# A change to a kernel

A Trainium2 kernel in raw Bass. Each change is traced through the code before it is run; then its result is given, and at the end why.

## The inputs

From the reference program:

~~~python
kernel_name = 'mk_adaln_d2_jaxref_r8_508d01'
~~~

The reference program's inputs, by name, type and shape:

~~~text
L0_attn_x: float32 [32, 256, 128]
L0_attn_Wq: float32 [128, 128]
L0_attn_bq: float32 [128]
L0_attn_Wk: float32 [128, 128]
L0_attn_bk: float32 [128]
L0_attn_Wv: float32 [128, 128]
L0_attn_bv: float32 [128]
L0_attn_Wo: float32 [128, 128]
L0_attn_bo: float32 [128]
L0_attn_slopes: float32 [16]
L0_ffn_router_weight: float32 [128, 16]
L0_ffn_gate_up_proj: float32 [16, 128, 128]
L0_ffn_gate_up_proj_bias: float32 [16, 128]
L0_ffn_down_proj: float32 [16, 64, 128]
L0_ffn_down_proj_bias: float32 [16, 128]
L0_c: float32 [32, 128]
L0_wmod: float32 [128, 768]
L1_attn_W_query: float32 [16, 128, 8]
L1_attn_W_key: float32 [16, 128, 8]
L1_attn_W_val: float32 [16, 128, 8]
L1_attn_W_out: float32 [16, 8, 128]
L1_ffn_router_w: float32 [16, 128]
L1_ffn_Wg: float32 [16, 128, 64]
L1_ffn_Wu: float32 [16, 128, 64]
L1_ffn_Wd: float32 [16, 64, 128]
L1_ffn_Sg: float32 [128, 256]
L1_ffn_Su: float32 [128, 256]
L1_ffn_Sd: float32 [256, 128]
L1_ffn_shared_gate_w: float32 [128, 1]
L1_c: float32 [32, 128]
L1_wmod: float32 [128, 768]
~~~

## The kernel

This version passes the check below. Parts that the changes do not touch are left out, as marked.

~~~python
from contextlib import ExitStack
import numpy as np
import concourse.bass as bass
from concourse import mybir
F32 = mybir.dt.float32
BF16 = mybir.dt.bfloat16
U32 = mybir.dt.uint32
I32 = mybir.dt.int32
ALU = mybir.AluOpType
ACT = mybir.ActivationFunctionType
AX_X = mybir.AxisListType.X
P = 128
B = 32
S = 256
TT = S // P
D = 128
H = 16
DH = D // H
E = 16
# ... lines 20 to 26 left out
UNITS = 2 * B
SCALE = float(DH) ** -0.5
# ... lines 29 to 35 stand in the diff
UNIT_AT = [sum(SIZES[:g]) for g in range(NG + 1)]
BLOCKS = [size * S * 2 // P + E for size in SIZES]
NB = max(BLOCKS)
# ... lines 39 to 48 stand in the diff
    def __init__(self, no):
        self.no = no
        self.layer = 0 if no < B else 1
        self.par = no % 2
        self.tri = no % 3
        self.batch = no - B * self.layer
        self.group = max(g for g in range(NG) if UNIT_AT[g] <= no)
        self.slot = no - UNIT_AT[self.group]
        self.last = no + 1 == UNIT_AT[self.group + 1]
    def count(self, per, c):
        return self.no * per + c
    def count1(self, per, c):
        return (self.no - B) * per + c
    def has(self, back):
        return self.no >= back
class Quad:
    def __init__(self, no):
        self.no = no
# ... lines 67 to 73 stand in the diff
        self.nth = (no - first) // LANES
        start = self.tail and self.nth == 0
        self.before = first - 1 if start else no - LANES if self.tail else no - 1
        self.before_bank = first - 2 + min(self.lane, 1) if start else no - LANES if self.tail else no - 2
        self.blk = self.bank = self.lane if self.tail else self.par
    def count1(self, c):
        return self.no - PIECE_AT[SECOND] + c
def at(step, after):
    n, k = divmod(step - after, H)
    return Unit(n) if k == 0 and 0 <= n < UNITS else None
def head_at(step, after):
    n, k = divmod(step - after, H)
    return (Unit(n), k) if 0 <= n < UNITS else (None, None)
END = (UNITS - 1) * H
# ... lines 88 to 104 stand in the diff
assert len(QUAD) == PIECE_AT[NG] and len(SCATTER) == len(GATHER) == 4 * UNITS and len(COMBINE) == UNITS
STEPS = max(COMBINE) + 8
# ... lines 107 to 115 stand in the diff
JOBS = {0: [("av0", 32, 0)], 1: [("sh1", 81, 0)], 2: [("o_t1", 50, 0)], 4: [("av1", 36, 0)],
# ... lines 117 to 123 left out
def build(nc, io, out):
    with ExitStack() as ctx:
        def sb(name, shape, dt=F32):
            return ctx.enter_context(nc.sbuf_tensor(name, shape, dt))
        def sem(name):
            return ctx.enter_context(nc.semaphore(name))
# ... lines 130 to 169 left out
        slopes = sb("slopes", [H, 1])
        ln_st = [sb(f"ln_st{i}", [P, TT, 6]) for i in range(2)]
# ... lines 172 to 177 stand in the diff
        qk_rest = sb("qk_rest", [P, 2 * S])
        qk_part = sb("qk_part", [P, 3, 2 * S], BF16)
        q_stk = [sb(f"q_stk{i}", [P, H // 2, S], BF16) for i in range(3)]
        k_stk = [sb(f"k_stk{i}", [P, H // 2, S], BF16) for i in range(3)]
        v_ext = [sb(f"v_ext{i}", [P, TT, H, VW]) for i in range(2)]
# ... lines 183 to 191 left out
        mod_in = [sb(f"mod_in{i}", [P, 3 * D]) for i in range(2)]
        h2_mid = sb("h2_mid", [P, TT, D])
        h2_row = [sb(f"h2_row{i}", [P, TT, D]) for i in range(10)]
# ... lines 195 to 201 stand in the diff
        sh_gate = sb("sh_gate", [P, TT])
        hot = [sb(f"hot{i}", [P, G, TT, 2, E], BF16) for i in range(2)]
# ... lines 204 to 212 left out
        more, before = (hot_start[:, i * E:(i + 1) * E, :] for i in range(2))
        start_of = sb("start_of", [P, G * TT * 2])
        slot = [sb(f"slot{i}", [P, n * TT * 2], U32) for i, n in enumerate(SIZES)]
# ... lines 216 to 222 left out
        sh_out = sb("sh_out", [P, TT, D])
        gate_s = [sb(f"gate_s{i}", [P, D]) for i in range(2)]
# ... lines 225 to 230 stand in the diff
        h_blk_t = [sb("h_blk_t", [P, QB * P])[:], late[:, 0:512], late[:, 2048:2560]]
        act = [sb("act", [P, QB * P])[:], late[:, 512:1024], late[:, 2560:3072]]
        act_t = [sb("act_t", [P, QB * P])[:], late[:, 1024:1536], late[:, 3072:3584]]
# ... lines 234 to 251 left out
        row_dram = [dram(f"row_dram{l}", (B, 4 * D), F32) for l in range(2)]
# ... lines 253 to 257 left out
        slot_dram = [dram(f"slot_dram{i}", (NB * P, D), F32) for i in range(3)]
        y_dram = [dram(f"y_dram{i}", (NB * P, D), F32) for i in range(3)]
        first_loaded, x_first, rest_loaded, x_rest = sem("first_loaded"), sem("x_first"), sem("rest_loaded"), sem("x_rest")
        pool_const, pool_mask, dve_const = sem("pool_const"), sem("pool_mask"), sem("dve_const")
        c_tanh, c_silu = sem("c_tanh"), sem("c_silu")
        mod_mm, mod_ok = sem("mod_mm"), sem("mod_ok")
        row_ok, row_stored = sem("row_ok"), sem("row_stored")
        bias_ok, bias_stored, bias_back = sem("bias_ok"), sem("bias_stored"), sem("bias_back")
# ... lines 266 to 276 stand in the diff
        stk_loaded = [sem("stk_loaded0"), sem("stk_loaded1")]
        v_ok = sem("v_ok")
# ... lines 279 to 283 left out
        st_mm, exp_done = sem("st_mm"), sem("exp_done")
        av_mm, o_ok = sem("av_mm"), sem("o_ok")
# ... lines 286 to 288 left out
        mod_loaded = [sem("mod_loaded0"), sem("mod_loaded1")]
        h2_step, h2_ok = sem("h2_step"), sem("h2_ok")
        top_step, z_ok, sg_ok, top_tanh = sem("top_step"), sem("z_ok"), sem("sg_ok"), sem("top_tanh")
        w_ok = sem("w_ok")
        hot_ok, hot_summed, two_ok, seen_step = sem("hot_ok"), sem("hot_summed"), sem("two_ok"), sem("seen_step")
# ... lines 294 to 303 left out
        tail_stored = [sem(f"tail_stored{i}") for i in range(LANES)]
        sh_mm, sh_th_ok, sh_glu_ok, sh_act_ok = sem("sh_mm"), sem("sh_th_ok"), sem("sh_glu_ok"), sem("sh_act_ok")
# ... lines 306 to 318 stand in the diff
        def ctx_turn(u):
            return u.no + (AT["ctx_t"] - AT["h_t"]) // H + 1
# ... lines 321 to 330 left out
        def y_freed(q):
            if q.tail and q.nth:
# ... lines 333 to 338 stand in the diff
            sp.dma_start(c_t[0][:], io["c0"]).then_inc(first_loaded, 16)
# ... lines 340 to 343 left out
            for dst, name in ((wq[0], "wq0"), (wk[0], "wk0"), (bq, "bq"), (bk, "bk"), (slopes, "slopes")):
                sp.dma_start(dst[:], io[name]).then_inc(first_loaded, 16)
            sp.dma_start(b_in, io["b_gu"]).then_inc(rest_loaded, 16)
            for dst, name in ((wv[0], "wv0"), (wo[0], "wo0"), (bv, "bv"), (bo, "bo"), (wr[0], "wr0"), (c_t[1], "c1")):
                sp.dma_start(dst[:], io[name]).then_inc(rest_loaded, 16)
            sp.dma_start(wmod[1], io["wmod1"]).then_inc(rest_loaded, 16)
            for dst, name in ((wq[1], "wq1"), (wk[1], "wk1"), (wv[1], "wv1"), (wo[1], "wo1"), (wsgu, "wsgu"), (wsd, "wsd"),
                              (wgu[0], "wgu0"), (wd[0], "wd0"), (wgu[1], "wgu1"), (wd[1], "wd1")):
                sp.dma_start(dst[:], io[name]).then_inc(rest_loaded, 16)
# ... lines 353 to 394 left out
            def part_rows(u):
# ... lines 396 to 398 left out
                dst = part_dram[u.par]
# ... lines 400 to 438 left out
            for step in range(FIRST, STEPS):
# ... lines 440 to 456 left out
                q = quad_at(step, "store")
# ... lines 458 to 468 stand in the diff
                    if u.has(2):
                        sp.wait_ge(h2_step, u.count(4, -4))
                        sp.wait_ge(att_scaled, u.count(1, -1))
                    sp.dma_start(mod_in[u.par][:], row_dram[u.layer][u.batch:u.batch + 1, 0:3 * D]
                                 .broadcast_to([P, 3 * D])).then_inc(mod_loaded[u.par], 16)
                u = at(step, 76)
                if u and u.layer == 1:
                    if u.no >= B + 2:
# ... lines 477 to 484 stand in the diff
                                 .broadcast_to([P, D])).then_inc(gate_b_in[u.par], 16)
                u = done_at(step, 7)
                if u and u.layer == 1:
                    sp.wait_ge(y_added, u.no + 1)
                    sp.dma_start(out[u.batch].rearrange("(t p) d -> p t d", p=P), x[:, u.batch, :, :])\
                      .then_inc(out_stored, 16)
            sp.wait_ge(out_stored, 16 * B)
        @block.gpsimd
        def _(pool):
            pool.wait_ge(dve_const, 1)
# ... lines 495 to 506 left out
                               pattern=[[1, E], [-1, E]], channel_multiplier=0).then_inc(pool_const, 1)
# ... lines 508 to 517 stand in the diff
                    pool.wait_ge(rank_dn_mm, u.no)
                    pool.wait_ge(seen_step, u.no - u.group)
                if u.slot == 0:
# ... lines 521 to 527 left out
            def scatter(u, j):
                if j == 0:
                    if u.has(2):
# ... lines 531 to 537 stand in the diff
                    pool.wait_ge(h2_step, u.count(4, 4))
                i = u.slot * 2 * TT + j
                pool.indirect_dma_start(slot_dram[u.group % 3], bass.IndirectOffsetOnAxis(ap=slot[u.group][:, i:i + 1], axis=0),
                                        h2_row[u.no % len(h2_row)][:, j // 2, :], None).then_inc(scattered[u.par], 16)
            def gather(u, j):
                if j == 0:
                    if u.slot == 0:
                        if u.group < TAIL:
                            pool.wait_ge(y_stored[u.group % 2], stored(u.group, PIECES[u.group]))
                        else:
                            for lane in range(LANES):
# ... lines 549 to 562 stand in the diff
                u = at(step, 60)
                if u:
                    pool.wait_ge(att_scaled, u.count(1, 1))
                    pool.tensor_tensor(x[:, u.batch, :, :], x[:, u.batch, :, :], att_tmp[:], ALU.add).then_inc(att_added, 1)
                q = quad_at(step, "product")
                if q and q.layer == 0:
# ... lines 569 to 571 left out
                    pool.tensor_tensor(act[0].rearrange("p (j f) -> p j f", j=QB)[:, :, 0:F],
                                       th_sb[0].rearrange("p (j f) -> p j f", j=QB), u_sb[:], ALU.mult).then_inc(act0_ok, 1)
                u = at(step, -21)
                if u:
                    pool.wait_ge(qk_hi, u.count(1, 1))
                    pool.tensor_tensor(qk_rest[:], qk_f[:], qk_part[:, 0, :], ALU.subtract).then_inc(qk_r, 1)
                u = at(step, -18)
                if u:
                    pool.wait_ge(qk_mid, u.count(1, 1))
                    pool.tensor_tensor(qk_part[:, 2, :], qk_rest[:], qk_part[:, 1, :], ALU.subtract).then_inc(qk_lo, 1)
                u = at(step, 78)
# ... lines 583 to 589 stand in the diff
                                       .broadcast_to([P, TT, D]), ALU.mult).then_inc(y_scaled, 1)
                    pool.wait_ge(y_scaled, u.count(1, 1))
                    pool.tensor_tensor(x[:, u.batch, :, :], x[:, u.batch, :, :], y_two[:], ALU.add).then_inc(y_added, 1)
                u = at(step, 89)
                if u and u.layer == 1:
                    pool.wait_ge(sh_scaled, u.count1(2, 2))
                    pool.tensor_tensor(x[:, u.batch, :, :], x[:, u.batch, :, :], sh_out[:], ALU.add).then_inc(sh_added, 1)
# ... lines 597 to 603 left out
        def _(sc):
            sc.wait_ge(first_loaded, 16 * FIRST_LOADS)
            sc.activation(c_th[0][:], c_t[0][:], ACT.Tanh, scale=0.5).then_inc(c_tanh, 1)
            sc.activation(bq_s[:], bq[:], ACT.Copy, scale=SCALE).then_inc(c_tanh, 1)
            sc.wait_ge(c_tanh, 2)
            sc.wait_ge(mod_ok, 2)
# ... lines 610 to 626 stand in the diff
                    sc.wait_ge(mod_ok, 4)
                if u.has(3):
                    sc.wait_ge(mxt0_v_mm, u.no - 2)
                sc.activation(h_t[u.tri][:], ps_job[BANK["h_t"]][:, 0:S], ACT.Identity,
                              scale=mod[u.layer][:, 1, u.batch:u.batch + 1],
                              bias=mod[u.layer][:, 0, u.batch:u.batch + 1]).then_inc(h_ok, 1)
            def take_o(u, g):
                sc.wait_ge(av_mm, u.count(4, g + 1))
                if g == 0 and u.has(2):
                    sc.wait_ge(ot_mm, u.count(2, -2))
                sc.activation(o_sb[u.par][:, g, :], ps_job[BANK[f"av{g}"]][:, 0:S], ACT.Copy).then_inc(o_ok, 1)
            def take_qk(u):
# ... lines 639 to 642 left out
                if u.layer == 0:
                    sc.activation(qk_f[:, 0:S], b[:, 0:S], ACT.Identity, scale=SCALE, bias=bq_s[:]).then_inc(qk_ok, 1)
                    sc.activation(qk_f[:, S:2 * S], b[:, S:2 * S], ACT.Identity, bias=bk[:]).then_inc(qk_ok, 1)
# ... lines 646 to 655 left out
            def tanh_gate(q):
# ... lines 657 to 661 left out
                else:
                    sc.wait_ge(gu_mm, q.no + 1)
                    gate = ps_lane[q.bank][:].rearrange("p (j g f) -> p j g f", j=QB, g=2)[:, :, 0, :]
                    sc.activation(th_sb[q.lane].rearrange("p (j f) -> p j f", j=QB), gate, ACT.Tanh, scale=0.5).then_inc(th_ok, 1)
            def take_act(q):
# ... lines 667 to 669 left out
                sc.activation(act_t[q.lane], ps_lane[q.bank][:], ACT.Copy).then_inc(at_ok, 1)
            def take_y(q):
# ... lines 672 to 674 left out
                sc.activation(y_sb[q.lane], ps_lane[q.bank][:], ACT.Copy).then_inc(y_ok, 1)
            def tanh_shared(u, c):
                sc.wait_ge(sh_mm, u.count1(FC, c + 1))
                if u.no > B or c:
                    sc.wait_ge(sh_act_ok, u.count1(FC, c))
                sc.activation(sh_th[:], ps_job[BANK[f"sh{c}"]][:, 0:S], ACT.Tanh, scale=0.5).then_inc(sh_th_ok, 1)
# ... lines 681 to 688 stand in the diff
                    if k >= 8:
                        sc.wait_ge(av_mm, u.count(4, (k - 8) // 4 + 1))
                    elif u.has(1):
                        sc.wait_ge(av_mm, u.count(4, (k + 8) // 4 - 3))
# ... lines 693 to 705 left out
                    take_act(q)
# ... lines 707 to 712 stand in the diff
                u = at(step, AT["qk"])
# ... lines 714 to 716 left out
                if u:
# ... lines 718 to 720 left out
                    sc.activation(qk_part[:, 0, :], qk_f[:], ACT.Copy).then_inc(qk_hi, 1)
                u = at(step, -19)
                if u:
                    sc.wait_ge(qk_r, u.count(1, 1))
                    sc.activation(qk_part[:, 1, :], qk_rest[:], ACT.Copy).then_inc(qk_mid, 1)
# ... lines 726 to 730 left out
                if u:
# ... lines 732 to 736 left out
                    sc.activation(v_ext[u.par][:, :, :, 0:DH],
                                  ps_job[BANK["v"]][:, S:2 * S].rearrange("p (t h d) -> p t h d", t=TT, h=H),
                                  ACT.Copy).then_inc(v_ok, 1)
                u = at(step, AT["ctx_t"])
                if u:
                    sc.wait_ge(h_ctx_mm, ctx_turn(u))
                    if u.has(1):
                        sc.wait_ge(wo_rt_mm, u.no)
                    sc.activation(ctx_t[:], ps_job[BANK["ctx_t"]][:, S:2 * S], ACT.Copy).then_inc(ctx_ok, 1)
                u = at(step, AT["h2_t"])
                if u:
# ... lines 748 to 752 left out
                    sc.activation(h2_t[:], ps_job[BANK["h2_t"]][:, S:2 * S], ACT.Copy).then_inc(h2_ok, 1)
                for c in range(FC):
                    u = at(step, AT[f"sh{c}"])
                    if u and u.layer == 1:
# ... lines 757 to 763 stand in the diff
                        sc.wait_ge(w_ok, u.count(2, 0))
                    if u.no > B:
# ... lines 766 to 771 stand in the diff
                pe.wait_ge(c_silu, 2 * l + 2)
                for i, ch in enumerate((0, 1)):
                    pe.matmul(ps_q[0][:, i * B:(i + 1) * B], wmod[l][:, ch * D:(ch + 1) * D], c_si[l][:],
# ... lines 775 to 779 left out
            def setup():
# ... lines 781 to 789 left out
                pe.wait_ge(dve_const, 5)
            pe.wait_ge(first_loaded, 16 * FIRST_LOADS)
            modulation(0)
            pe.wait_ge(dve_const, 4)
            pe.wait_ge(pool_const, 6)
            def taken(name, u):
                return {"h_t": (h_ok, u.no + 1), "max_t0": (mxt_ok, u.count(2, 1)), "max_t1": (mxt_ok, u.count(2, 2)),
# ... lines 797 to 799 left out
                        "rank": (plan_step, u.group * PLAN + 1) if u.last else (rank_step, u.count(2, 1)),
# ... lines 801 to 807 stand in the diff
                    u.last if name == "owner" else u.layer == 1 if name in ("sh0", "sh1", "sh_dn") else True)]
            def free_bank(step):
                for s in range(step - 2, step - 2 * H, -2):
# ... lines 811 to 819 left out
            def quad_transpose(q):
                if q.tail:
                    pe.wait_ge(tail_loaded[q.lane], (q.nth + 1) * 16)
                    if q.lane == 2 and q.nth == 0:
                        pe.wait_ge(max_done, S_DONE)
# ... lines 825 to 883 left out
            def project_qk(u):
                pe.wait_ge(h_ok, u.count(1, 1))
# ... lines 886 to 888 left out
            def project_v(u):
                b = columns("v")
                for t in range(TT):
                    mm = pe.matmul(b[:, t * D:(t + 1) * D], h_t[u.tri][:, t * P:(t + 1) * P], wv[u.layer][:],
# ... lines 893 to 899 stand in the diff
            def transpose_ctx(u):
# ... lines 901 to 915 left out
            def transpose_rows(u):
                pe.wait_ge(h2_step, u.count(4, 4))
# ... lines 918 to 920 left out
            def router(u):
# ... lines 922 to 1056 left out
        def _(dve):
            def fill(stack, value):
                pair = np.array([(value << 16) | value], np.uint32).view(np.float32)[0]
                for r in (32, 96):
                    last = dve.memset(stack[r:r + 32].bitcast(F32), float(pair))
# ... lines 1062 to 1116 left out
            def setup():
# ... lines 1118 to 1131 left out
                dve.memset(b_stack[:], 0.0).then_inc(dve_const, 1)
                dve.memset(sh_out[:], 0.0)
# ... lines 1134 to 1165 stand in the diff
                                             in1=mod_in[u.par][:, 2 * D:3 * D], op0=ALU.mult, op1=ALU.add)\
                       .then_inc(h2_step, 1)
            def max_split(u, half):
                src, part = mx[:, half], mx_part[half]
# ... lines 1170 to 1172 left out
                dve.tensor_copy(part[:, :, 0, :], src).then_inc(mx_split, 1)
                dve.wait_ge(mx_split, u.count(4, 2 * half + 1))
                dve.tensor_tensor(part[:, :, 1, :], src, part[:, :, 0, :], ALU.subtract).then_inc(mx_split, 1)
            def normalise(u, t):
# ... lines 1177 to 1180 left out
                if t == 0 and u.has(1):
                    dve.wait_ge(h_ctx_mm, ctx_turn(u) - 1)
# ... lines 1183 to 1185 left out
            def top_two(u, part):
                r = ps_job[BANK["router"]][:, S:S + TT * 32].rearrange("p (t e) -> p t e", e=32)
# ... lines 1188 to 1194 stand in the diff
                    if u.layer == 1:
# ... lines 1196 to 1216 stand in the diff
                if u.has(2):
                    sent = Unit(u.no - 2)
                    if not sent.last:
# ... lines 1220 to 1223 left out
            def top_weights(u):
                dve.wait_ge(top_tanh, u.count(1, 1))
                for k, sign in ((0, 0.25), (1, -0.25)):
                    dve.tensor_scalar(w_top[:, u.no, k, :], dz_th[:, 0, :], sign, 0.25, ALU.mult, ALU.add).then_inc(w_ok, 1)
                if u.layer == 1:
                    if u.no > B:
                        dve.wait_ge(sh_scaled, u.count1(2, 0))
                    dve.tensor_scalar(sh_gate[:], dz_th[:, 1, :], 0.25, 0.25, ALU.mult, ALU.add).then_inc(sg_ok, 1)
# ... lines 1232 to 1295 left out
            def quad_act(q):
# ... lines 1297 to 1301 left out
                dve.scalar_tensor_tensor(out=th, in0=th, scalar=1.0, in1=g_sb[:] if q.layer == 0 else gate,
                                         op0=ALU.add, op1=ALU.mult).then_inc(glu_ok, 1)
# ... lines 1304 to 1308 left out
            def shared_act(u, c):
                dve.wait_ge(sh_th_ok, u.count1(FC, c + 1))
                b = ps_job[BANK[f"sh{c}"]]
                dve.scalar_tensor_tensor(out=sh_th[:], in0=sh_th[:], scalar=1.0, in1=b[:, 0:S], op0=ALU.add,
                                         op1=ALU.mult).then_inc(sh_glu_ok, 1)
# ... lines 1314 to 1316 left out
                dve.tensor_tensor(sh_act[:, c, :], sh_th[:], b[:, S:2 * S], ALU.mult).then_inc(sh_act_ok, 1)
            def shared_out(u):
                dve.wait_ge(rank_dn_mm, u.no + 1)
                dve.wait_ge(sg_ok, u.count1(1, 1))
                dve.wait_ge(gate_s_in[u.par], ((u.no - B) // 2 + 1) * 16)
# ... lines 1322 to 1349 stand in the diff
            for step in range(FIRST, STEPS):
                if step == SETUP:
# ... lines 1352 to 1375 left out
                if u:
                    dve.wait_ge(wo_rt_mm, u.no + 1)
                    dve.wait_ge(mod_loaded[u.par], (u.no // 2 + 1) * 16)
                    if u.has(1):
                        dve.wait_ge(att_added, u.count(1, 0))
                    dve.tensor_tensor(att_tmp[:], ps_job[BANK["wo"]][:, 0:TT * D].rearrange("p (t d) -> p t d", d=D),
                                      mod_in[u.par][:, 0:D].rearrange("p (o d) -> p o d", o=1).broadcast_to([P, TT, D]),
                                      ALU.mult).then_inc(att_scaled, 1)
# ... lines 1384 to 1387 left out
                for part in range(3):
                    u = at(step, 74 + part // 2)
                    if u:
                        top_two(u, part)
# ... lines 1392 to 1398 stand in the diff
                if u:
# ... lines 1400 to 1404 left out
                if u and u.last:
                    plan(u)
# ... lines 1407 to 1413 stand in the diff
                    if u.no == SPLIT_B:
# ... lines 1415 to 1429 stand in the diff
                    dve.wait_ge(av_mm, 4 * UNITS)
                    for lane in range(1, LANES):
                        dve.memset(act[lane].rearrange("p (j f) -> p j f", j=QB)[:, :, F:P], 0.0).then_inc(lanes_clear, 1)
# ... lines 1433 to 1439 stand in the diff
    from concourse.bass_utils import run_bass_kernel_spmd
# ... lines 1441 to 1474 left out
~~~

## The check

Each version is built for the chip and then run in the instruction-level simulator with its race detector on. The run must end, and the outputs must be finite and agree with the reference within bounds. A version can fail by a data race, a semaphore race, a deadlock, NaN or inf, wrong values, a read of memory that it has not written, or a refusal by the build. The simulator fills memory that was never written with NaN and refuses most reads of bytes that still belong to an earlier tile.

## Change 1, to the kernel above

~~~diff
--- before.py
+++ after.py
@@ -29,7 +29,7 @@
 EPS = 1e-5
 ALPHA, LIMIT = 1.702, 7.0
 VW = 32
-SIZES = [8] * 7 + [4] * 2
+SIZES = [8] * 6 + [6, 6, 4]
 G = max(SIZES)
 NG = len(SIZES)
 QB = 4
@@ -39,10 +39,12 @@
 PIECES = [n // QB for n in BLOCKS]
 PIECE_AT = [sum(PIECES[:g]) for g in range(NG + 1)]
 SECOND = UNIT_AT.index(B)
-TAIL = NG - 3
+TAIL = NG - 2
+LATE = TAIL - 1
+RING = 4
 LANES = 3
 PLAN = 9
-FIRST = -34
+FIRST = -44
 SETUP = -14
 ST_AT = 26
 class Unit:
@@ -67,7 +69,7 @@
         self.group = max(g for g in range(NG) if PIECE_AT[g] <= no)
         self.i = no - PIECE_AT[self.group]
         self.layer = 0 if self.group < SECOND else 1
-        self.tail = self.group >= TAIL
+        self.quick, self.tail = self.group >= LATE, self.group >= TAIL
         first = PIECE_AT[TAIL]
         self.par = no % 2
         self.lane = (no - first) % LANES if self.tail else 0
@@ -88,17 +90,15 @@
 SCATTER, GATHER, QUAD, COMBINE = {}, {}, {}, {}
 for g in range(NG):
     last = (UNIT_AT[g + 1] - 1) * H
-    late = g - TAIL + 1
+    late = g - LATE + 1
     for n in range(2 * TT * SIZES[g]):
-        i, j = n // 4, n % 4
-        SCATTER[last + 91 + 15 * i + 2 * j if late < 0 else
-                END + (-165 + n * 5 // 2, -37 + n * 8 // 5, 27 + n * 8 // 5, 93 + n)[late]] = (UNIT_AT[g] + i, j)
+        SCATTER[last + 92 + n * 3 // 2 if late < 2 else END + (31, 90)[late - 2] + n] = (UNIT_AT[g] + n // 4, n % 4)
     for i in range(PIECES[g]):
-        QUAD[last + 211 + 32 * (i // 3) + (0, 11, 21)[i % 3] if late < 0 else
-             END + (-45 + 8 * i, 58 + 4 * i, 106 + 4 * i, 140 + 4 * i)[late]] = PIECE_AT[g] + i
+        QUAD[last + 147 + 32 * (i // 3) + (0, 11, 21)[i % 3] if late < 0 else
+             END + (-109 + 8 * i, -11 + 6 * i, 56 + 4 * i, 112 + 4 * i)[late]] = PIECE_AT[g] + i
     for i in range(SIZES[g]):
-        first = last + 348 + (H if late < -1 else H // 2) * i if late < 0 else END + (62, 114, 146, 180)[late] + 4 * i
-        apart, lag = (2, 11) if late < 0 else (1, 6)
+        first = last + 286 + 8 * i if late < 0 else END + (-2 + 5 * i, 58 + 4 * i, 107 + 4 * i, 152 + 4 * i)[late]
+        apart, lag = (2, 13) if late < 0 else (1, 9)
         for j in range(2 * TT):
             GATHER[first + apart * j] = (UNIT_AT[g] + i, j)
         COMBINE[first + lag] = UNIT_AT[g] + i
@@ -107,9 +107,9 @@
 STAGE = {"blocks": (0, 0), "gate_up": (3, 3), "clip": (3, 3), "tanh": (5, 3), "act": (6, 3), "product": (7, 7), "act_t": (10, 6),
          "down": (15, 9), "store": (16, 10), "load": (-12, -5)}
 def quad_at(step, stage):
-    for tail, after in enumerate(STAGE[stage]):
+    for quick, after in enumerate(STAGE[stage]):
         q = Quad(QUAD[step - after]) if step - after in QUAD else None
-        if q and q.tail == tail:
+        if q and q.quick == quick:
             return q
 def done_at(step, after):
     return Unit(COMBINE[step - after]) if step - after in COMBINE else None
@@ -172,6 +172,8 @@
         ln_mv = [sb(f"ln_mv{i}", [P, TT, 2]) for i in range(2)]
         ln_ve = [sb(f"ln_ve{i}", [P, TT]) for i in range(2)]
         ln_rs = [sb(f"ln_rs{i}", [P, TT]) for i in range(2)]
+        ln_neg = sb("ln_neg", [P, TT])
+        ln_shift = sb("ln_shift", [P, TT])
         xn = sb("xn", [P, TT, D])
         h_t = [sb(f"h_t{i}", [P, S]) for i in range(3)]
         qk_f = sb("qk_f", [P, 2 * S])
@@ -195,7 +197,6 @@
         h2_t = sb("h2_t", [P, S])
         top8 = sb("top8", [P, TT, 8])
         idx8 = sb("idx8", [P, TT, 8], U32)
-        idx_f = sb("idx_f", [P, TT, 2])
         dz = sb("dz", [P, 2, TT])
         dz_th = sb("dz_th", [P, 2, TT])
         w_top = sb("w_top", [P, UNITS, 2, TT])
@@ -225,6 +226,9 @@
         gate_b = [sb(f"gate_b{i}", [P, D]) for i in range(2)]
         y_in = [sb(f"y_in{i}", [P, TT, 2, D]) for i in range(2)]
         y_two = sb("y_two", [P, TT, D])
+        spare = k_stk[0][:].rearrange("p h t -> p (h t)").bitcast(F32).rearrange("p (i t k d) -> p i t k d", i=2, t=TT, k=2)
+        y_rows = [y_in[0][:], y_in[1][:], spare[:, 0], spare[:, 1]]
+        gate_late = [v[:].rearrange("p t h v -> p (t h v)").rearrange("p (u d) -> p u d", d=D) for v in v_ext]
         late = prob[:].rearrange("p a b -> p (a b)")
         stack = [q[:].rearrange("p h t -> p (h t)").bitcast(F32) for q in q_stk]
         h_blk = [sb("h_blk0", [P, QB * D])[:], sb("h_blk1", [P, QB * D])[:], stack[1][:, 0:QB * D]]
@@ -266,11 +270,11 @@
         ali_ok, ali_stored, ali_back = sem("ali_ok"), sem("ali_stored"), sem("ali_back")
         bov_mm, bov_ok, bo_stored, bo_back = sem("bov_mm"), sem("bov_ok"), sem("bo_stored"), sem("bo_back")
         zeros_in = sem("zeros_in")
-        slots_clear = sem("slots_clear")
+        slots_clear = [sem(f"slots_clear{i}") for i in range(3)]
         lanes_clear = sem("lanes_clear")
         ln_done = [sem("ln1_done"), sem("ln2_done")]
         ln_rstd = [sem("ln1_rstd"), sem("ln2_rstd")]
-        h_ctx_mm, h_ok = sem("h_ctx_mm"), sem("h_ok")
+        xn_ok, h_ctx_mm, h_ok = sem("xn_ok"), sem("h_ctx_mm"), sem("h_ok")
         qk_mm, qk_ok = sem("qk_mm"), sem("qk_ok")
         qk_hi, qk_r, qk_mid, qk_lo = sem("qk_hi"), sem("qk_r"), sem("qk_mid"), sem("qk_lo")
         parts_stored = sem("parts_stored")
@@ -306,13 +310,15 @@
         sh_scaled, sh_added = sem("sh_scaled"), sem("sh_added")
         gate_s_in = [sem("gate_s_in0"), sem("gate_s_in1")]
         gate_b_in = [sem("gate_b_in0"), sem("gate_b_in1")]
-        y_gathered = [sem("y_gathered0"), sem("y_gathered1")]
+        y_gathered = [sem(f"y_gathered{i}") for i in range(RING)]
+        gates_in = sem("gates_in")
         y_one, y_summed, y_scaled, y_added = sem("y_one"), sem("y_summed"), sem("y_scaled"), sem("y_added")
         out_stored = sem("out_stored")
         FIRST_LOADS = 7
         REST_LOADS = 20
         ROW_STEPS = 7
         SPLIT_B = 8
+        CLEAR = 6
         S_DONE = UNITS * H
         def h_turn(u):
             return u.no + 1
@@ -333,6 +339,11 @@
                 return tail_stored[q.lane], q.nth * 16
             last = Quad(PIECE_AT[TAIL] - 1 if q.tail else q.no - 1)
             return y_stored[last.group % 2], stored(last.group, last.i + 1)
+        def y_buf(u):
+            if u.group < LATE:
+                return u.par, (u.no // 2 + 1) * 64
+            i, n = u.no % RING, (u.no - UNIT_AT[LATE]) // RING + 1
+            return i, ((UNIT_AT[LATE] // 2 if i < 2 else 0) + n) * 64
         block = ctx.enter_context(nc.Block())
         @block.sync
         def _(sp):
@@ -458,11 +469,11 @@
                 if q:
                     quad_store(q)
                 q = quad_at(step, "load")
-                if q and (q.i or q.tail):
+                if q and (q.i or q.quick):
                     quad_load(q)
-                if step + 5 in QUAD:
-                    q = Quad(QUAD[step + 5])
-                    if q.i == 0 and not q.tail:
+                if step + 6 in QUAD:
+                    q = Quad(QUAD[step + 6])
+                    if q.i == 0 and not q.quick:
                         quad_load(q)
                 u = at(step, 44)
                 if u:
@@ -477,8 +488,15 @@
                         sp.wait_ge(sh_scaled, u.count1(2, -2))
                     sp.dma_start(gate_s[u.par][:], row_dram[1][u.batch:u.batch + 1, 3 * D:4 * D]
                                  .broadcast_to([P, D])).then_inc(gate_s_in[u.par], 16)
+                if step == END + 47:
+                    sp.wait_ge(av_mm, 4 * UNITS)
+                    sp.wait_ge(row_stored, 32)
+                    for i, dst in enumerate(gate_late):
+                        first = Unit(UNIT_AT[LATE] + 8 * i).batch
+                        sp.dma_start(dst, row_dram[1][first:first + 8, 3 * D:4 * D].rearrange("(o u) d -> o u d", o=1)
+                                     .broadcast_to([P, 8, D])).then_inc(gates_in, 16)
                 u = done_at(step, -6)
-                if u:
+                if u and u.group < LATE:
                     if u.has(2):
                         sp.wait_ge(y_scaled, u.count(1, -1))
                     sp.dma_start(gate_b[u.par][:], row_dram[u.layer][u.batch:u.batch + 1, 3 * D:4 * D]
@@ -508,10 +526,17 @@
             pool.affine_select(out=tri_b[:], in_=tri_b[:], compare_op=ALU.is_gt, fill=0.0, base=0,
                                pattern=[[1, P]], channel_multiplier=-1).then_inc(pool_const, 1)
             def rstd(u, i):
-                pool.wait_ge(ln_done[i], u.count((6, 4)[i], 4))
+                c = u.count((4, 2)[i], 0)
+                pool.wait_ge(ln_done[i], u.count(4, 4))
+                if i == 0 and u.has(1):
+                    pool.wait_ge(xn_ok, u.count(2, 0))
                 pool.tensor_scalar(ln_ve[i][:], ln_mv[i][:, :, 1], EPS, None, ALU.add).then_inc(ln_rstd[i], 1)
-                pool.wait_ge(ln_rstd[i], u.count(2, 1))
+                pool.wait_ge(ln_rstd[i], c + 1)
                 pool.tensor_tensor(ln_rs[i][:], ln_ve[i][:], neg_half[:], ALU.pow).then_inc(ln_rstd[i], 1)
+                if i == 0:
+                    pool.tensor_scalar(ln_neg[:], ln_mv[0][:, :, 0], -1.0, None, ALU.mult).then_inc(ln_rstd[0], 1)
+                    pool.wait_ge(ln_rstd[0], c + 3)
+                    pool.tensor_tensor(ln_shift[:], ln_neg[:], ln_rs[0][:], ALU.mult).then_inc(ln_rstd[0], 1)
             def count_seen(u):
                 pool.wait_ge(hot_summed, u.no + 1)
                 if u.has(1):
@@ -531,7 +556,7 @@
                         pool.wait_ge(scattered[u.par], u.no // 2 * 64)
                     if u.slot == 0:
                         pool.wait_ge(slot_ok, u.group + 1)
-                        pool.wait_ge(slots_clear, 48)
+                        pool.wait_ge(slots_clear[u.group % 3], CLEAR * 16)
                         if u.group >= 3:
                             for par in range(2):
                                 pool.wait_ge(blk_loaded[par], PIECE_AT[u.group - 2] // 2 * 16)
@@ -549,14 +574,18 @@
                                 pool.wait_ge(tail_stored[lane], (PIECE_AT[u.group + 1] - PIECE_AT[TAIL] + LANES - 1 - lane) // LANES * 16)
                     if u.no < 2:
                         pool.wait_ge(row_stored, 32)
+                    elif u.no < UNIT_AT[LATE] + 2:
+                        pool.wait_ge(y_summed, u.count(2, -2))
+                    elif u.no < UNIT_AT[LATE] + RING:
+                        pool.wait_ge(st_mm, S_DONE)
                     else:
-                        pool.wait_ge(y_summed, u.count(2, -2))
+                        pool.wait_ge(y_summed, u.count(2, 2 - 2 * RING))
                 i = u.slot * 2 * TT + j
-                pool.indirect_dma_start(y_in[u.par][:, j // 2, j % 2, :], None, y_dram[u.group % 3],
+                pool.indirect_dma_start(y_rows[y_buf(u)[0]][:, j // 2, j % 2, :], None, y_dram[u.group % 3],
                                         bass.IndirectOffsetOnAxis(ap=slot[u.group][:, i:i + 1], axis=0))\
-                    .then_inc(y_gathered[u.par], 16)
+                    .then_inc(y_gathered[y_buf(u)[0]], 16)
             for step in range(FIRST, STEPS):
-                for i, after in ((0, -32), (1, 63)):
+                for i, after in ((0, -42), (1, 63)):
                     u = at(step, after)
                     if u:
                         rstd(u, i)
@@ -583,7 +612,7 @@
                 if u:
                     count_seen(u)
                 u = done_at(step, 2)
-                if u and u.group < TAIL - 1:
+                if u and u.group < LATE:
                     pool.wait_ge(y_summed, u.count(2, 2))
                     pool.wait_ge(gate_b_in[u.par], (u.no // 2 + 1) * 16)
                     pool.tensor_tensor(y_two[:], y_two[:], gate_b[u.par][:].rearrange("p (o d) -> p o d", o=1)
@@ -610,17 +639,34 @@
             def setup():
                 sc.wait_ge(rest_loaded, 16 * REST_LOADS)
                 sc.activation(c_th[1][:], c_t[1][:], ACT.Tanh, scale=0.5).then_inc(c_tanh, 1)
-            def clear_slots():
-                sc.wait_ge(dve_const, 6)
-                for i in range(3):
-                    sc.dma_start(slot_dram[i].rearrange("(j p) d -> p j d", p=P),
-                                 sh_out[:, 0:1, :].broadcast_to([P, NB, D])).then_inc(slots_clear, 16)
+            def clear_slots(i, part):
+                if i == 0 and part == 0:
+                    sc.wait_ge(dve_const, 6)
+                n = NB // CLEAR
+                sc.dma_start(slot_dram[i].rearrange("(j p) d -> p j d", p=P)[:, part * n:(part + 1) * n, :],
+                             sh_out[:, 0:1, :].broadcast_to([P, n, D])).then_inc(slots_clear[i], 16)
             def take_max_t(u, half):
                 sc.wait_ge((mxt0_v_mm, mxt1_h2_mm)[half], u.no + 1)
                 if u.has(1):
                     sc.wait_ge(mx_stored[half], u.count(16, 0))
                 sc.activation(mx_t[half][:], ps_job[BANK[f"max_t{half}"]][:].bitcast(BF16)[0:2 * H // 2, 0:S], ACT.Copy)\
                    .then_inc(mxt_ok, 1)
+            def norm_apply(u):
+                sc.wait_ge(ln_rstd[0], u.count(4, 4))
+                if u.has(1):
+                    sc.wait_ge(h_ctx_mm, h_turn(u) - 1)
+                for t in range(TT):
+                    sc.activation(xn[:, t, :], x[:, u.batch, t, :], ACT.Identity, scale=ln_rs[0][:, t:t + 1],
+                                  bias=ln_shift[:, t:t + 1]).then_inc(xn_ok, 1)
+            def first_rows(u):
+                i, gathered = y_buf(u)
+                sc.wait_ge(y_gathered[i], gathered)
+                sc.wait_ge(w_ok, u.count(2, 2))
+                if u.has(1):
+                    sc.wait_ge(y_added, u.no)
+                for t in range(TT):
+                    sc.activation(y_two[:, t, :], y_rows[i][:, t, 0, :], ACT.Copy, scale=w_top[:, u.no, 0, t:t + 1])\
+                      .then_inc(y_one, 1)
             def take_h(u):
                 sc.wait_ge(h_ctx_mm, h_turn(u))
                 if u.no == B:
@@ -681,8 +727,8 @@
             for step in range(FIRST, STEPS):
                 if step == SETUP:
                     setup()
-                if step == 40:
-                    clear_slots()
+                if step in range(40, 40 + 10 * 3 * CLEAR, 10):
+                    clear_slots(*divmod((step - 40) // 10, CLEAR))
                 u, k = head_at(step, ST_AT)
                 if u:
                     sc.wait_ge(st_mm, u.count(16, k + 1))
@@ -707,6 +753,9 @@
                 q = quad_at(step, "down")
                 if q:
                     take_y(q)
+                u = at(step, -33)
+                if u:
+                    norm_apply(u)
                 u = at(step, AT["h_t"])
                 if u:
                     take_h(u)
@@ -757,7 +806,7 @@
                         tanh_shared(u, c)
                 u = at(step, 77)
                 if u:
-                    sc.wait_ge(top_step, u.count(6, 6))
+                    sc.wait_ge(top_step, u.count(5, 5))
                     if u.layer == 1:
                         sc.wait_ge(z_ok, u.count1(1, 1))
                     if u.has(1):
@@ -766,6 +815,9 @@
                         sc.wait_ge(sg_ok, u.count1(1, 0))
                     n = 1 + u.layer
                     sc.activation(dz_th[:, 0:n, :], dz[:, 0:n, :], ACT.Tanh, scale=0.5).then_inc(top_tanh, 1)
+                u = done_at(step, -2)
+                if u:
+                    first_rows(u)
         @block.tensor
         def _(pe):
             def modulation(l):
@@ -801,7 +853,7 @@
                         "v": (v_ok, u.no + 1), "ctx_t": (ctx_ok, u.no + 1), "wo": (att_scaled, u.no + 1),
                         "owner": (column_ok, u.group + 1), "sh0": (sh_act_ok, u.count1(FC, 1)),
                         "sh1": (sh_act_ok, u.count1(FC, 2)), "sh_dn": (sh_scaled, u.count1(2, 2)), "h2_t": (h2_ok, u.no + 1),
-                        "router": (top_step, u.count(6, 4))}[name]
+                        "router": (top_step, u.count(5, 4))}[name]
             def standing(step):
                 units = [(name, at(step, after)) for name, after, _ in JOBS.get(step % H, ())]
                 return [(name, u) for name, u in units if u and (
@@ -893,7 +945,7 @@
                                    start=True, stop=True)
                 return mm
             def transpose_h(u):
-                pe.wait_ge(ln_done[0], u.count(6, 6))
+                pe.wait_ge(xn_ok, u.count(2, 2))
                 for t in range(TT):
                     mm = pe.transpose(columns("h_t")[:, t * P:(t + 1) * P], xn[:, t, :], ident[:])
                 return mm
@@ -1134,32 +1186,26 @@
                 pad = act[0].rearrange("p (j f) -> p j f", j=QB)
                 dve.memset(pad[:, :, F + 1:P], 0.0)
                 dve.memset(pad[:, :, F:F + 1], 2.0).then_inc(dve_const, 1)
-            def norm_stats(u, i, per):
+            def norm_stats(u, i):
                 if u.has(1):
-                    dve.wait_ge(ln_rstd[i], u.count(2, 0))
+                    dve.wait_ge(ln_rstd[i], u.count((4, 2)[i], 0))
                 for t in range(TT):
                     dve.bn_stats(ln_st[i][:, t, :], x[:, u.batch, t, :]).then_inc(ln_done[i], 1)
-                dve.wait_ge(ln_done[i], u.count(per, 2))
+                dve.wait_ge(ln_done[i], u.count(4, 2))
                 for t in range(TT):
                     dve.bn_aggr(ln_mv[i][:, t, :], ln_st[i][:, t, :]).then_inc(ln_done[i], 1)
-            def norm_apply(u):
-                dve.wait_ge(ln_rstd[0], u.count(2, 2))
-                if u.has(1):
-                    dve.wait_ge(h_ctx_mm, h_turn(u) - 1)
-                for t in range(TT):
-                    dve.tensor_scalar(xn[:, t:t + 1, :], x[:, u.batch, t:t + 1, :], ln_mv[0][:, t, 0:1],
-                                      ln_rs[0][:, t:t + 1], ALU.subtract, ALU.mult).then_inc(ln_done[0], 1)
+            def norm_middle(u):
+                dve.wait_ge(ln_rstd[1], u.count(2, 2))
+                dve.wait_ge(mod_loaded[u.par], (u.no // 2 + 1) * 16)
+                for t in range(TT):
+                    dve.scalar_tensor_tensor(out=h2_mid[:, t, :], in0=x[:, u.batch, t, :], scalar=ln_mv[1][:, t, 0:1],
+                                             in1=mod_in[u.par][:, D:2 * D], op0=ALU.subtract, op1=ALU.mult)\
+                       .then_inc(h2_step, 1)
             def norm_rows(u):
                 row = h2_row[u.no % len(h2_row)]
-                dve.wait_ge(ln_rstd[1], u.count(2, 2))
-                dve.wait_ge(mod_loaded[u.par], (u.no // 2 + 1) * 16)
                 if u.no >= len(h2_row):
                     sent = Unit(u.no - len(h2_row))
                     dve.wait_ge(scattered[sent.par], (sent.no // 2 + 1) * 64)
-                for t in range(TT):
-                    dve.scalar_tensor_tensor(out=h2_mid[:, t, :], in0=x[:, u.batch, t, :], scalar=ln_mv[1][:, t, 0:1],
-                                             in1=mod_in[u.par][:, D:2 * D], op0=ALU.subtract, op1=ALU.mult)\
-                       .then_inc(h2_step, 1)
                 for t in range(TT):
                     dve.wait_ge(h2_step, u.count(4, t + 1))
                     dve.scalar_tensor_tensor(out=row[:, t, :], in0=h2_mid[:, t, :], scalar=ln_rs[1][:, t:t + 1],
@@ -1188,7 +1234,7 @@
                 if part == 0:
                     dve.wait_ge(wo_rt_mm, router_turn(u))
                     if u.has(1):
-                        dve.wait_ge(top_step, u.count(6, 0))
+                        dve.wait_ge(top_step, u.count(5, 0))
                     for t in range(TT):
                         dve.max(top8[:, t, :], r[:, t, 0:E]).then_inc(top_step, 1)
                 if part == 1:
@@ -1196,21 +1242,20 @@
                         if u.no > B:
                             dve.wait_ge(top_tanh, u.no)
                         dve.tensor_copy(dz[:, 1, :], r[:, :, E]).then_inc(z_ok, 1)
-                    dve.wait_ge(top_step, u.count(6, 2))
+                    dve.wait_ge(top_step, u.count(5, 2))
+                    if u.has(1):
+                        dve.wait_ge(hot_ok, u.no)
                     for t in range(TT):
                         dve.max_index(idx8[:, t, :], top8[:, t, :], r[:, t, 0:E]).then_inc(top_step, 1)
                 if part == 2:
-                    dve.wait_ge(top_step, u.count(6, 4))
                     if u.has(1):
-                        dve.wait_ge(hot_ok, u.no)
                         dve.wait_ge(top_tanh, u.no)
-                    dve.tensor_copy(idx_f[:], idx8[:, :, 0:2]).then_inc(top_step, 1)
                     dve.tensor_tensor(dz[:, 0, :], top8[:, :, 0], top8[:, :, 1], ALU.subtract).then_inc(top_step, 1)
             def one_hot(u):
-                dve.wait_ge(top_step, u.count(6, 6))
+                dve.wait_ge(top_step, u.count(5, 4))
                 if u.slot == 0 and u.group >= 2:
                     dve.wait_ge(slot_ok, u.group - 1)
-                dve.tensor_tensor(hot[u.group % 2][:, u.slot], idx_f[:].rearrange("p t (k o) -> p t k o", o=1)
+                dve.tensor_tensor(hot[u.group % 2][:, u.slot], idx8[:, :, 0:2].rearrange("p t (k o) -> p t k o", o=1)
                                   .broadcast_to([P, TT, 2, E]), iota_e[:].rearrange("p (a b e) -> p a b e", a=1, b=1)
                                   .broadcast_to([P, TT, 2, E]), ALU.is_equal).then_inc(hot_ok, 1)
                 dve.wait_ge(hot_ok, u.no + 1)
@@ -1322,28 +1367,23 @@
                 if u.no > B:
                     dve.wait_ge(sh_added, u.count1(1, 0))
                 else:
-                    dve.wait_ge(slots_clear, 48)
+                    for cleared in slots_clear:
+                        dve.wait_ge(cleared, CLEAR * 16)
                 for t in range(TT):
                     dve.scalar_tensor_tensor(out=sh_out[:, t, :], in0=ps_job[BANK["sh_dn"]][:, S + t * D:S + (t + 1) * D],
                                              scalar=sh_gate[:, t:t + 1], in1=gate_s[u.par][:], op0=ALU.mult, op1=ALU.mult)\
                        .then_inc(sh_scaled, 1)
             def combine(u):
-                dve.wait_ge(y_gathered[u.par], (u.no // 2 + 1) * 64)
-                dve.wait_ge(w_ok, u.count(2, 2))
-                if u.has(1):
-                    dve.wait_ge(y_added, u.no)
-                for t in range(TT):
-                    dve.tensor_scalar(y_two[:, t, :], y_in[u.par][:, t, 0, :], w_top[:, u.no, 0, t:t + 1], None, ALU.mult)\
-                       .then_inc(y_one, 1)
                 for t in range(TT):
                     dve.wait_ge(y_one, u.count(2, t + 1))
-                    dve.scalar_tensor_tensor(out=y_two[:, t, :], in0=y_in[u.par][:, t, 1, :], scalar=w_top[:, u.no, 1, t:t + 1],
+                    dve.scalar_tensor_tensor(out=y_two[:, t, :], in0=y_rows[y_buf(u)[0]][:, t, 1, :], scalar=w_top[:, u.no, 1, t:t + 1],
                                              in1=y_two[:, t, :], op0=ALU.mult, op1=ALU.add).then_inc(y_summed, 1)
             def add_rows(u):
                 dve.wait_ge(y_summed, u.count(2, 2))
-                dve.wait_ge(gate_b_in[u.par], (u.no // 2 + 1) * 16)
+                dve.wait_ge(gates_in, 32)
                 dve.wait_ge(sh_added, u.count1(1, 1))
-                dve.tensor_tensor(y_two[:], y_two[:], gate_b[u.par][:].rearrange("p (o d) -> p o d", o=1)
+                i, j = divmod(u.no - UNIT_AT[LATE], 8)
+                dve.tensor_tensor(y_two[:], y_two[:], gate_late[i][:, j].rearrange("p (o d) -> p o d", o=1)
                                   .broadcast_to([P, TT, D]), ALU.mult).then_inc(y_scaled, 1)
                 dve.wait_ge(y_scaled, u.count(1, 1))
                 dve.tensor_tensor(x[:, u.batch, :, :], x[:, u.batch, :, :], y_two[:], ALU.add).then_inc(y_added, 1)
@@ -1392,7 +1432,7 @@
                 u = at(step, 76)
                 if u:
                     one_hot(u)
-                u = at(step, 79)
+                u = at(step, 80)
                 if u:
                     top_weights(u)
                 u = at(step, AT["rank"])
@@ -1407,7 +1447,7 @@
                 u = at(step, AT["owner"])
                 if u and u.last:
                     owners(u)
-                u = at(step, -33)
+                u = at(step, -43)
                 if u:
                     if u.no == 0:
                         dve.wait_ge(x_first, 16 * TT)
@@ -1415,15 +1455,15 @@
                         dve.wait_ge(x_rest, 16 * TT)
                     if u.layer == 1:
                         dve.wait_ge(y_added, u.no - B + 1)
-                    norm_stats(u, 0, 6)
-                u = at(step, -30)
-                if u:
-                    norm_apply(u)
+                    norm_stats(u, 0)
                 u = at(step, 62)
                 if u:
                     dve.wait_ge(att_added, u.count(1, 1))
-                    norm_stats(u, 1, 4)
+                    norm_stats(u, 1)
                 u = at(step, 65)
+                if u:
+                    norm_middle(u)
+                u = at(step, 68)
                 if u:
                     norm_rows(u)
                 if step == END + 50:
@@ -1433,7 +1473,7 @@
                 u = done_at(step, 0)
                 if u:
                     combine(u)
-                    if u.group >= TAIL - 1:
+                    if u.group >= LATE:
                         add_rows(u)
 def kernel(**inputs):
     import concourse.bacc as bacc
~~~

### Trace

1. Hunks in order.
- SIZES becomes six 8s, then 6, 6, 4; TAIL = NG-2; LATE, RING and FIRST = -44 are new.
- `Quad.quick` selects the stage timing; the SCATTER, QUAD, GATHER and COMBINE tables are rewritten.
- `ln_neg` and `ln_shift` are added and `idx_f` goes.
- `y_rows` adds two buffers in `k_stk[0]`; `gate_late` lives in `v_ext`.
- `slots_clear` splits in three; `xn_ok` and `gates_in` are new; `y_gathered` becomes four.
- SP loads late gates. Pool `rstd` makes the shift. ScalarE takes `norm_apply` and `first_rows`.
- `top_step` goes from 6 to 5 per unit. `norm_rows` is split in two.

2. Sizes. 48+6+6+4 = 64. UNIT_AT = 0, 8, 16, 24, 32, 40, 48, 54, 60, 64. SECOND = 4, LATE = 6 (unit 48), TAIL = 7. BLOCKS are 48, 40, 40, 32; PIECES 12, 10, 10, 8; PIECE_AT[6..9] = 72, 82, 92, 100, all even. NB/CLEAR = 8 exactly. `plan` and `owners` are mostly left out, so their handling of six units cannot be read.

3. Tables, with END = 1008. `late = g - LATE + 1`, so index 0 is group 5 and index 1 is group 6. QUAD for g<5 covers last+147 to last+264, and the next group starts at last+275. Group 5 covers END-109 to -21, group 6 END-11 to +43, group 7 +56 to +92, group 8 +112 to +140. Scatters of 32 end at last+138; loads begin at last+141. GATHER for g<5 covers last+286 to +348, then END-2..+36, +58..+81, +107..+130, +152..+167. No key collides, so the length assert holds.

4. `quad_at` returns only one quad: can a quick one hide behind a slow one? Group 5's last quad has "down" at END-6 and "store" at END-5; group 6's first has END-2 and END-1. For "load", slow ends at END-33 and quick starts at END-16. For "act_t", END-11 against END-5. Nothing is dropped.

5. Order of waits between queues. Group 5's last store falls at END-5 and its gather at END-2. Group 6 gives +53 and +58, group 7 +102 and +107, group 8 +150 and +152. Group 7's first load is at END+51 while its last scatter is at END+54. SP would simply stand there; Pool's steps 51 to 54 scatter unit 59 and need `h2_step`, whose SP inputs `mod_in`, up to that of unit 63, were issued by END+44. No cycle shows.

6. Does the gather into `k_stk[0]` block Pool too early? `elif u.no < UNIT_AT[LATE] + RING` applies to units 50 and 51, gathered at END+66 and +70. The scores end at step END+26+15 = END+41. So `pool.wait_ge(st_mm, S_DONE)` is satisfied by earlier work. 8*256 bf16 is 1024 fp32, equal to 2*2*2*128. All visible readers of k_stk are done by that count.

7. Ring counts. Unit 48 uses buffer 0, whose previous user is unit 46; 2*48-2 = 94 covers units through 46. Unit 49 needs 96, through 47. Unit 52 needs 2*52-6 = 98, through 48, the previous user of buffer 0. `y_buf` for unit 48 expects (24+1)*64, matching 24 even units before it; unit 50 expects 64. Each next group of four DMAs on a semaphore starts only after the previous count was consumed, so partial counts cannot mix.

8. `first_rows` runs at COMBINE-2 and waits `y_added` = u.no. In group 5 the spacing is 5, so Pool's addition for u-1 comes at COMBINE-3. In group 6 DVE adds at COMBINE-4. Pool's gather of unit i needs the sum of i-2: 5i against 5i-1 in group 5, and 8i against 8i-3 before. No circle. The write of `y_two` follows the previous unit's `y_added`, its last reader.

9. `gate_late`. The view is 2*16*32 = 1024 fp32 = 8*128. SP waits `av_mm` 256 at END+47; the last `mod_in` load was at END+44, and group 6's last piece loaded at END+38, so PE is not starved. Batches 16..23 and 24..31 match `divmod(u.no - 48, 8)`. Two DMAs give 32, the count `add_rows` waits for. `gate_b` now serves units below 48 only, on both SP and Pool.

10. LayerNorm. `ln_done[0]` is now 4 per unit, and `norm_stats`, `rstd` and PE's `transpose_h` (moved to `xn_ok`) agree. Pool increments `ln_rstd[0]` four times: the wait c+1 covers `ln_ve`, c+3 covers the power and `ln_neg`. The shift is -mean*rstd, so ScalarE's affine gives (x-mean)*rstd. Rewriting `ln_rs[0]` waits `xn_ok` 2*no, and `ln_mv` waits 4*no. `xn` waits `h_ctx_mm` of the previous unit. Scale and bias as [P,1] operands are legal on ScalarE by the Trainium skill's page on activation LUTs.

11. Layer 1 starts earlier: unit 32 statistics at 512-43 = 469 need unit 0's `y_added`, at 112+299+2 = 413. Unit 56 needs unit 24: 853 against 797. Margins stay positive.

12. Split rows. `norm_middle` at 65 precedes `norm_rows` at 68; `h2_step` stays 4 per unit. `norm_rows` keeps the explicit wait for its two middle writes. Unit u+10 reaches its row at 16u+228; a slot-0 unit's scatter ends near 16u+208. The `scattered` wait keeps the order.

13. Routing. `top_step` is two max, two max_index, one difference. `one_hot` waits 4, the scalar tanh 5, and PE's router bank 4. `max_index` waits `hot_ok` before reusing `idx8`. Is a uint32 input beside `iota_e` legal? The Trainium skill says VectorE converts integer operands to fp32, exact below 2^24; indices are under 16.

14. Clearing. ScalarE issues 18 DMAs from step 40 to 210. Group 0 scatters at 204 after buffer 0's six; `slots_clear[g % 3]` waits 96. `shared_out` waits all three before touching `sh_out`.

15. Scatter reuse: group 8 waits PIECE_AT[6]//2 = 36 loads per parity, which covers group 5, the earlier owner of slot_dram[2]. Tail stores are (18+2-lane)//3 = 6 per lane. Both agree.

16. Weighing. No printed line yields a fault. The riskiest new access is the gather into `k_stk[0]`, closed by `pool.wait_ge(st_mm, S_DONE)`; the late gates in `v_ext` are closed by `sp.wait_ge(av_mm, 4 * UNITS)`. The residue is unseen code for groups of six and the quad waits. The forecast is a pass.

Verdict before the run: it passes the check (chance of passing: 77 in 100).

### Result

The version passed the check. It also gave the right result on a Trainium2 chip.

## Why change 1 passed

A near version failed with a semaphore race:

~~~text
SemaphoreRace: Pool (I-2970) waits for semaphore $124 slots_clear >= 96, which can be met by Activation (I-6519) (incremented it to 16), Activation (I-6575) (incremented it to 32), Activation (I-6625) (incremented it to 48), Activation (I-6681) (incremented it to 64), Activation (I-6742) (incremented it to 80), Activation (I-6796) (incremented it to 96) and also by Activation (I-7142) (incremented it to 192), Activation (I-7205) (incremented it to 208), Activation (I-7259) (incremented it to 224), Activation (I-7313) (incremented it to 240), Activation (I-7374) (incremented it to 256), Activation (I-7432) (incremented it to 272): on hardware the wait may pass after either.
~~~

From that version to this one (the hunks that bear on the fault; 5 others are left out):

~~~diff
--- before.py
+++ after.py
@@ -271,5 +271,5 @@
         bov_mm, bov_ok, bo_stored, bo_back = sem("bov_mm"), sem("bov_ok"), sem("bo_stored"), sem("bo_back")
         zeros_in = sem("zeros_in")
-        slots_clear = sem("slots_clear")
+        slots_clear = [sem(f"slots_clear{i}") for i in range(3)]
         lanes_clear = sem("lanes_clear")
         ln_done = [sem("ln1_done"), sem("ln2_done")]
@@ -558,5 +557,5 @@
                     if u.slot == 0:
                         pool.wait_ge(slot_ok, u.group + 1)
-                        pool.wait_ge(slots_clear, (min(u.group, 2) + 1) * CLEAR * 16)
+                        pool.wait_ge(slots_clear[u.group % 3], CLEAR * 16)
                         if u.group >= 3:
                             for par in range(2):
@@ -646,5 +645,5 @@
                 n = NB // CLEAR
                 sc.dma_start(slot_dram[i].rearrange("(j p) d -> p j d", p=P)[:, part * n:(part + 1) * n, :],
-                             sh_out[:, 0:1, :].broadcast_to([P, n, D])).then_inc(slots_clear, 16)
+                             sh_out[:, 0:1, :].broadcast_to([P, n, D])).then_inc(slots_clear[i], 16)
             def take_max_t(u, half):
                 sc.wait_ge((mxt0_v_mm, mxt1_h2_mm)[half], u.no + 1)
@@ -1369,5 +1368,6 @@
                     dve.wait_ge(sh_added, u.count1(1, 0))
                 else:
-                    dve.wait_ge(slots_clear, 3 * CLEAR * 16)
+                    for cleared in slots_clear:
+                        dve.wait_ge(cleared, CLEAR * 16)
                 for t in range(TT):
                     dve.scalar_tensor_tensor(out=sh_out[:, t, :], in0=ps_job[BANK["sh_dn"]][:, S + t * D:S + (t + 1) * D],
~~~

The clear of `slot_dram` is now 18 ScalarE DMAs, issued from step 40 to 210, while group 0 scatters from step 204 on. Both versions therefore mean to let group 0 pass once buffer 0 alone is clear.

The deciding rule is in the Trainium skill's DMA page: DMAs need not complete in issue order, and a wait below the total of a semaphore shared by DMAs in flight together can be filled by the later ones. The message applies the same rule.

The near version did `.then_inc(slots_clear, 16)` for all three buffers and let Pool wait `(min(u.group, 2) + 1) * CLEAR * 16`, which is 96 for group 0. The message names that Pool wait. It can be met by the six increments to 96, and also by those that reached 192 to 272, the 12th to 17th of the 18. Rows scattered into buffer 0 could then meet a clear still in flight.

Here `.then_inc(slots_clear[i], 16)` gives each buffer its own semaphore. Six increments of 16 make 96, and `pool.wait_ge(slots_clear[u.group % 3], CLEAR * 16)` asks for all of them, so no other clear can fill it. DVE waits for the total of each in `for cleared in slots_clear` before it rewrites `sh_out`. The kernel before the change was protected because it waited 48, the total of its three DMAs.

The trace in hindsight. The forecast was right. Step 14 touches the deciding place: "`slots_clear[g % 3]` waits 96". It does not say why one semaphore per buffer is used, nor that 96 is that semaphore's total. Step 16 ranked the gather into `k_stk[0]` as riskiest instead.

Steps 2 and 16 leave open the unseen code for groups of six, and step 6 rests on visible readers only. The pass settles, for the simulator, the six-unit groups, the uint32 operand of step 13 and the late buffers; the correct chip run agrees.

To carry over. When one DMA is split into parts so that consumers can start after some of them, check that every wait asks for the whole total of its semaphore, or that each increment it does not count is ordered after the wait or after the increments it counts. A partial count on a semaphore shared by DMAs in flight does not tell which of them landed.
